# Second-layer attention mask moved from the Tensor engine to the Vector engine; identity and −0.5 constants shared by both passes; FFN prologue loads and waits regrouped

A Trainium2 kernel in raw Bass, reviewed for correctness before it was run.

## The reference

~~~python
import numpy as np
import jax
import jax.numpy as jnp
def _softmax(x, axis=-1):
    return jax.nn.softmax(x, axis=axis)
def _gelu(x):
    return jax.nn.gelu(x, approximate=True)
def _silu(x):
    return jax.nn.silu(x)
def _sigmoid(x):
    return jax.nn.sigmoid(x)
def _layernorm(x, axis=-1, eps=1e-05):
    m = jnp.mean(x, axis=axis, keepdims=True)
    v = jnp.var(x, axis=axis, keepdims=True)
    return (x - m) / jnp.sqrt(v + eps)
def _scatter_add(tgt, idx, src, axis=0):
    return tgt.at[idx].add(src)
def _segment_sum(src, seg, n):
    return jax.ops.segment_sum(src, seg, n)
kernel_name = 'mk_adj_preln_d1_adj_r2_35d757'
def setup_inputs(seed: int=0):
    np.random.seed(seed)
    _w = jnp.asarray
    def _rec_inputs():
        import jax
        import jax.numpy as jnp
        _gk = jax.random.key(seed)
        x = 1.444e-06 + 0.02 * jax.random.normal(jax.random.fold_in(_gk, 1), (64, 128, 512), jnp.float32)
        _w = (1.0 + jnp.arange(128, dtype=jnp.float32)) ** (-0.5)
        _w = _w / _w.mean()
        _pij = jnp.clip(0.03125 * _w[:, None] * _w[None, :], 0.0, 1.0)
        _a = jax.random.uniform(jax.random.fold_in(_gk, 2), (64, 128, 128)) < _pij
        _a = jnp.logical_or(_a, jnp.eye(128, dtype=bool))
        _af = _a.astype(jnp.float32)
        adj = _af
        return (x, adj)
    x, adj = _rec_inputs()
    def _L0_gnn_setup():
        import jax, jax.numpy as jnp
        import numpy as np
        B, N, D, H = (4, 1024, 512, 8)
        HD = D // H
        SCALE = HD ** (-0.5)
        LN_EPS = 1e-05
        def _lin(x, w, b):
            return x @ w.T + b
        def _ln(x, g, b):
            m = x.mean(-1, keepdims=True)
            v = ((x - m) ** 2).mean(-1, keepdims=True)
            return (x - m) / jnp.sqrt(v + LN_EPS) * g + b
        def _attn(q, k, v, mask):
            Bq, Nt, _ = q.shape
            Ns = k.shape[1]
            qh = q.reshape(Bq, Nt, H, HD).transpose(0, 2, 1, 3)
            kh = k.reshape(Bq, Ns, H, HD).transpose(0, 2, 1, 3)
            vh = v.reshape(Bq, Ns, H, HD).transpose(0, 2, 1, 3)
            scores = jnp.einsum('bhid,bhjd->bhij', qh, kh) * SCALE
            scores = jnp.where(mask[:, None] > 0, scores, -jnp.inf)
            w = jax.nn.softmax(scores, axis=-1)
            out = jnp.einsum('bhij,bhjd->bhid', w, vh)
            return out.transpose(0, 2, 1, 3).reshape(Bq, Nt, D)
        key = jax.random.key(seed)
        ks = jax.random.split(key, 16)
        pe = jax.random.normal(ks[0], (B, N, D), jnp.float32) * 0.02
        inc = jax.random.randint(ks[1], (B, N, N), 0, 2).astype(jnp.float32)
        inc = jnp.maximum(inc, jnp.eye(N, dtype=jnp.float32)[None])
        def w(k, o, i):
            return jax.random.normal(k, (o, i), jnp.float32) / np.sqrt(i)
        inp = {'prompt_embeddings': pe, 'incidence_matrix': inc, 'n2e_q_w': w(ks[2], D, D), 'n2e_q_b': jnp.zeros((D,), jnp.float32), 'n2e_k_w': w(ks[3], D, D), 'n2e_k_b': jnp.zeros((D,), jnp.float32), 'n2e_v_w': w(ks[4], D, D), 'n2e_v_b': jnp.zeros((D,), jnp.float32), 'e2n_q_w': w(ks[5], D, D), 'e2n_q_b': jnp.zeros((D,), jnp.float32), 'e2n_k_w': w(ks[6], D, D), 'e2n_k_b': jnp.zeros((D,), jnp.float32), 'e2n_v_w': w(ks[7], D, D), 'e2n_v_b': jnp.zeros((D,), jnp.float32), 'norm1_g': jnp.ones((D,), jnp.float32), 'norm1_b': jnp.zeros((D,), jnp.float32), 'norm2_g': jnp.ones((D,), jnp.float32), 'norm2_b': jnp.zeros((D,), jnp.float32), 'norm3_g': jnp.ones((D,), jnp.float32), 'norm3_b': jnp.zeros((D,), jnp.float32), 'ffn_w1': w(ks[8], 4 * D, D), 'ffn_b1': jnp.zeros((4 * D,), jnp.float32), 'ffn_w2': w(ks[9], D, 4 * D), 'ffn_b2': jnp.zeros((D,), jnp.float32)}
        return inp
    _L0_gnn_all = _L0_gnn_setup()
    _L0_gnn_in = {k: v for k, v in _L0_gnn_all.items() if k in ('n2e_q_w', 'n2e_q_b', 'n2e_k_w', 'n2e_k_b', 'n2e_v_w', 'n2e_v_b', 'e2n_q_w', 'e2n_q_b', 'e2n_k_w', 'e2n_k_b', 'e2n_v_w', 'e2n_v_b', 'norm1_g', 'norm1_b', 'norm2_g', 'norm2_b', 'norm3_g', 'norm3_b', 'ffn_w1', 'ffn_b1', 'ffn_w2', 'ffn_b2')}
    del _L0_gnn_all
    return {'x': x, 'adj': adj, 'L0_gnn_n2e_q_w': _L0_gnn_in['n2e_q_w'], 'L0_gnn_n2e_q_b': _L0_gnn_in['n2e_q_b'], 'L0_gnn_n2e_k_w': _L0_gnn_in['n2e_k_w'], 'L0_gnn_n2e_k_b': _L0_gnn_in['n2e_k_b'], 'L0_gnn_n2e_v_w': _L0_gnn_in['n2e_v_w'], 'L0_gnn_n2e_v_b': _L0_gnn_in['n2e_v_b'], 'L0_gnn_e2n_q_w': _L0_gnn_in['e2n_q_w'], 'L0_gnn_e2n_q_b': _L0_gnn_in['e2n_q_b'], 'L0_gnn_e2n_k_w': _L0_gnn_in['e2n_k_w'], 'L0_gnn_e2n_k_b': _L0_gnn_in['e2n_k_b'], 'L0_gnn_e2n_v_w': _L0_gnn_in['e2n_v_w'], 'L0_gnn_e2n_v_b': _L0_gnn_in['e2n_v_b'], 'L0_gnn_norm1_g': _L0_gnn_in['norm1_g'], 'L0_gnn_norm1_b': _L0_gnn_in['norm1_b'], 'L0_gnn_norm2_g': _L0_gnn_in['norm2_g'], 'L0_gnn_norm2_b': _L0_gnn_in['norm2_b'], 'L0_gnn_norm3_g': _L0_gnn_in['norm3_g'], 'L0_gnn_norm3_b': _L0_gnn_in['norm3_b'], 'L0_gnn_ffn_w1': _L0_gnn_in['ffn_w1'], 'L0_gnn_ffn_b1': _L0_gnn_in['ffn_b1'], 'L0_gnn_ffn_w2': _L0_gnn_in['ffn_w2'], 'L0_gnn_ffn_b2': _L0_gnn_in['ffn_b2']}
def reference(x, adj, L0_gnn_n2e_q_w, L0_gnn_n2e_q_b, L0_gnn_n2e_k_w, L0_gnn_n2e_k_b, L0_gnn_n2e_v_w, L0_gnn_n2e_v_b, L0_gnn_e2n_q_w, L0_gnn_e2n_q_b, L0_gnn_e2n_k_w, L0_gnn_e2n_k_b, L0_gnn_e2n_v_w, L0_gnn_e2n_v_b, L0_gnn_norm1_g, L0_gnn_norm1_b, L0_gnn_norm2_g, L0_gnn_norm2_b, L0_gnn_norm3_g, L0_gnn_norm3_b, L0_gnn_ffn_w1, L0_gnn_ffn_b1, L0_gnn_ffn_w2, L0_gnn_ffn_b2):
    import jax
    import jax.numpy as jnp
    def _L0_gnn_ref(prompt_embeddings, incidence_matrix, n2e_q_w, n2e_q_b, n2e_k_w, n2e_k_b, n2e_v_w, n2e_v_b, e2n_q_w, e2n_q_b, e2n_k_w, e2n_k_b, e2n_v_w, e2n_v_b, norm1_g, norm1_b, norm2_g, norm2_b, norm3_g, norm3_b, ffn_w1, ffn_b1, ffn_w2, ffn_b2):
        import jax, jax.numpy as jnp
        import numpy as np
        B, N, D, H = (4, 1024, 512, 8)
        HD = D // H
        SCALE = HD ** (-0.5)
        LN_EPS = 1e-05
        def _lin(x, w, b):
            return x @ w.T + b
        def _ln(x, g, b):
            m = x.mean(-1, keepdims=True)
            v = ((x - m) ** 2).mean(-1, keepdims=True)
            return (x - m) / jnp.sqrt(v + LN_EPS) * g + b
        def _attn(q, k, v, mask):
            Bq, Nt, _ = q.shape
            Ns = k.shape[1]
            qh = q.reshape(Bq, Nt, H, HD).transpose(0, 2, 1, 3)
            kh = k.reshape(Bq, Ns, H, HD).transpose(0, 2, 1, 3)
            vh = v.reshape(Bq, Ns, H, HD).transpose(0, 2, 1, 3)
            scores = jnp.einsum('bhid,bhjd->bhij', qh, kh) * SCALE
            scores = jnp.where(mask[:, None] > 0, scores, -jnp.inf)
            w = jax.nn.softmax(scores, axis=-1)
            out = jnp.einsum('bhij,bhjd->bhid', w, vh)
            return out.transpose(0, 2, 1, 3).reshape(Bq, Nt, D)
        pe = prompt_embeddings
        n2e_mask = incidence_matrix.transpose(0, 2, 1)
        eq = _lin(pe, n2e_q_w, n2e_q_b)
        nk = _lin(pe, n2e_k_w, n2e_k_b)
        nv = _lin(pe, n2e_v_w, n2e_v_b)
        edge_features = _attn(eq, nk, nv, n2e_mask)
        edge_features = _ln(edge_features + pe, norm1_g, norm1_b)
        nq = _lin(pe, e2n_q_w, e2n_q_b)
        ek = _lin(edge_features, e2n_k_w, e2n_k_b)
        ev = _lin(edge_features, e2n_v_w, e2n_v_b)
        node_updates = _attn(nq, ek, ev, incidence_matrix)
        node_features = _ln(pe + node_updates, norm2_g, norm2_b)
        h = jax.nn.gelu(_lin(node_features, ffn_w1, ffn_b1), approximate=False)
        out = _ln(node_features + _lin(h, ffn_w2, ffn_b2), norm3_g, norm3_b)
        return out
    h = jnp.maximum(_layernorm(x, axis=-1), 0.0)
    x = x + _L0_gnn_ref(h, adj, L0_gnn_n2e_q_w, L0_gnn_n2e_q_b, L0_gnn_n2e_k_w, L0_gnn_n2e_k_b, L0_gnn_n2e_v_w, L0_gnn_n2e_v_b, L0_gnn_e2n_q_w, L0_gnn_e2n_q_b, L0_gnn_e2n_k_w, L0_gnn_e2n_k_b, L0_gnn_e2n_v_w, L0_gnn_e2n_v_b, L0_gnn_norm1_g, L0_gnn_norm1_b, L0_gnn_norm2_g, L0_gnn_norm2_b, L0_gnn_norm3_g, L0_gnn_norm3_b, L0_gnn_ffn_w1, L0_gnn_ffn_b1, L0_gnn_ffn_w2, L0_gnn_ffn_b2)
    return x
_drawn_inputs = setup_inputs
def setup_inputs(seed=0):
    import zlib
    import numpy as np
    out = dict(_drawn_inputs(seed))
    spreads = {'L0_gnn_n2e_q_b': (0.0, 0.597),
     'L0_gnn_n2e_k_b': (0.0, 0.8),
     'L0_gnn_n2e_v_b': (0.0, 0.1),
     'L0_gnn_e2n_q_b': (0.0, 0.1),
     'L0_gnn_e2n_k_b': (0.0, 0.8),
     'L0_gnn_e2n_v_b': (0.0, 0.1),
     'L0_gnn_norm1_g': (1.0, 0.2),
     'L0_gnn_norm1_b': (0.0, 0.1),
     'L0_gnn_norm2_g': (1.0, 0.2),
     'L0_gnn_norm2_b': (0.0, 0.1),
     'L0_gnn_norm3_g': (1.0, 0.2),
     'L0_gnn_norm3_b': (0.0, 0.1),
     'L0_gnn_ffn_b1': (0.0, 0.1),
     'L0_gnn_ffn_b2': (0.0, 0.1)}
    factors = {}
    for name, (base, spread) in spreads.items():
        noise = np.random.default_rng([zlib.crc32(name.encode()), seed]).standard_normal(out[name].shape)
        drawn = base * np.exp(spread * noise) if base else spread * noise
        out[name] = jnp.asarray(drawn.astype(out[name].dtype))
    for name, factor in factors.items():
        out[name] = (out[name] * factor).astype(out[name].dtype)
    return out
~~~

## The kernel before

This version passed the check below.

Parts that the change does not touch are left out, as marked.

~~~python
from contextlib import ExitStack
import concourse.bass as bass
from concourse import mybir
F32 = mybir.dt.float32
F32R = mybir.dt.float32r
BF16 = mybir.dt.bfloat16
ALU = mybir.AluOpType
ACT = mybir.ActivationFunctionType
AX = mybir.AxisListType
P = 128
D = 512
KT = D // P
H = 8
HD = D // H
HU = H // 2
HV = HD + 1
GB = 4
R = GB * P
DF = 2048
FT = DF // P
LN_EPS = 1e-5
SCALE = HD ** -0.5
MASKED = -1e30
UNITS = 4 * GB
TILES = 24
PRO_TILES = 12
TILE_KIND = ([("q2", 0), ("q2", 1), ("q2", 2), ("ev", 0), ("q2", 3), ("ev", 1), ("ev", 2)]
             + [("ek", m) for m in range(KT)] + [("ev", 3)]
             + [(w, m) for m in range(KT) for w in ("q", "k")] + [("v", b) for b in range(GB)])
TILE_OF = {k: t for t, k in enumerate(TILE_KIND)}
HALVES_L0 = (1,) * 8
HALVES_L1 = (3,) * 8
TRANSPOSES = 8
# ... lines 34 to 131 left out
    eng.wait_ge(sem, value)
def wait_alone(eng, sem, value):
    if isinstance(value, int) and value <= 0:
        return
    eng.wait_ge(sem, value)
    eng.nop(nofuse=True)
def attention_pass(nc, x, adj, w, cols, rows_in, n2):
    ngroups = x.shape[0] // GB
    W_ORDER = ["q", "k", "v", "q2", "ek", "ev"]
    COL = {"q": 0, "k": 1, "q2": 2, "ek": 3, "g1": 4, "b1": 5}
    x_v = x.rearrange("(g b) p d -> g b p d", b=GB)
    n2_v = n2.rearrange("(g b) p d -> g b p d", b=GB)
    adj_v = adj.rearrange("(g b) i j -> g i b j", b=GB)
# ... lines 145 to 149 left out
    with ctx:
        def sb(name, shape, dt=F32):
            return ctx.enter_context(nc.sbuf_tensor(name, shape, dt))
        def sem(name):
            return ctx.enter_context(nc.semaphore(name))
# ... lines 155 to 163 left out
        prob = [sb(f"prob{i}", [P, HU * P]) for i in range(2)]
        probT = sb("probT", [P, HU * P])
        bias_row = {"v": sb("bias_v", [P, D]), "ev": sb("bias_ev", [P, D])}
        col = sb("col", [P, 6, KT])
        adj_in = sb("adj_in", [P, GB, P])
        mask = sb("mask", [P, GB, P], BF16)
        ident = sb("ident", [P, P])
        ident_b = sb("ident_b", [P, P], BF16)
        neg_half = sb("neg_half", [P, 1])
        peak = sb("peak", [P, 2, HU])
        recip = sb("recip", [P, 2, HU])
        st_row, st_x = sb("st_row", [P, GB, 6]), sb("st_x", [P, 2, 6])
        mv_row, mv_x = sb("mv_row", [P, GB, 2]), sb("mv_x", [P, 2, 2])
        var_row, var_x = sb("var_row", [P, 1]), sb("var_x", [P, 1])
        ln_row = sb("ln_row", [P, GB, 2])
        ln_next, ln_cur = sb("ln_next", [P, GB, 2]), sb("ln_cur", [P, GB, 2])
        bank = [ctx.enter_context(nc.psum_tensor(f"bank{i}", [P, 512], F32)) for i in range(8)]
        ps_scores, ps_tile, ps_av = bank[0:2], bank[2:4], bank[4:6]
        ps_probT, ps_turn = bank[6], bank[7]
        s_const = sem("s_const")
        s_ident0, s_ident = sem("s_ident0"), sem("s_ident")
        s_ones = sem("s_ones")
        s_stage = [sem(f"s_stage{i}") for i in range(2)]
        s_matvec = sem("s_matvec")
        s_bias = sem("s_bias")
        s_fold = sem("s_fold")
        s_whi, s_wlo = sem("s_whi"), sem("s_wlo")
        s_adj = sem("s_adj")
        s_mask = sem("s_mask")
        s_xin = [sem(f"s_xin{i}") for i in range(2)]
        s_xfirst = [sem(f"s_xfirst{i}") for i in range(2)]
        s_hin = [sem(f"s_hin{i}") for i in range(2)]
        s_hagain = sem("s_hagain")
        s_scores, s_peak, s_shift, s_exp = sem("s_scores"), sem("s_peak"), sem("s_shift"), sem("s_exp")
        s_pt, s_pt_evac = sem("s_pt"), sem("s_pt_evac")
        s_av, s_recip, s_norm, s_add = sem("s_av"), sem("s_recip"), sem("s_norm"), sem("s_add")
# ... lines 200 to 211 left out
        def wait_tile(eng, g, t):
            wait(eng, s_evac[t % 2], (PRO_TILES + TILES * g) // 2 + t // 2 + 1 if isinstance(g, int)
                 else g * (TILES // 2) + (PRO_TILES // 2 + t // 2 + 1))
        def parity_heads(ap, par):
            return ap.rearrange("p (j two d) -> p two j d", two=2, d=HD)[:, par]
        def run_groups(eng, body):
# ... lines 218 to 223 left out
        def _(sp):
# ... lines 225 to 228 left out
            def load_adj(g):
                src = adj_v[g] if isinstance(g, int) else adj_v[bass.ds(g, 1)].rearrange("o i b j -> (o i) b j")
                sp.dma_start(adj_in[:, :, :], src).then_inc(s_adj, 16)
            def store_n2(g, b):
                wait_alone(sp, s_store[(b - 1) % GB], (g + (1 if b else 0)) * 16)
# ... lines 234 to 239 left out
            for i, k in enumerate(W_ORDER):
# ... lines 241 to 243 left out
                if i == 1:
                    sp.dma_start(col[:, :, :], cols).then_inc(s_const, 16)
                    for kk, src in zip(("v", "ev"), rows_in):
                        sp.dma_start(bias_row[kk][:, :], src.partition_broadcast(P)).then_inc(s_const, 16)
                    load_adj(0)
            sp.wait_ge(s_turn, 4)
            load_h(0, 0)
            def body(g, first, last):
                for step in steps_of_group(first, last):
# ... lines 253 to 259 left out
                    elif step[0] == "load_h":
                        layer, b = step[1:]
                        unit = 8 * layer + 2 * b - 3
                        wait_alone(sp, s_add, g * UNITS + unit + 1 if not (first and unit < 0) else 0)
                        load_h(g + 1 if layer == 2 else g, b)
                    elif step[0] == "load_adj":
                        wait_alone(sp, s_mask, g * GB + GB)
                        load_adj(g + 1)
                    elif step[0] == "apply" and step[1] != 0:
                        gg, b = (g if step[1] == 1 else g - 1), step[2]
                        wait_alone(sp, s_apply, gg * 8 + 4 + b + 1)
                        store_n2(gg, b)
            run_groups(sp, body)
# ... lines 273 to 278 left out
        def _(pool):
            nc.gpsimd.memset(ident[:, :], 0.0).then_inc(s_ident0, 1)
            nc.gpsimd.memset(ident_b[:, :], 0.0).then_inc(s_ident0, 1)
            nc.gpsimd.memset(neg_half[:, :], -0.5).then_inc(s_ident0, 1)
            pool.wait_ge(s_ident0, 3)
            for m in (ident, ident_b):
                nc.gpsimd.affine_select(out=m[:, :], in_=m[:, :], compare_op=ALU.not_equal, fill=1.0,
                                        base=0, pattern=[[-1, P]], channel_multiplier=1).then_inc(s_ident, 1)
            def make_mask(g, b):
                wait_alone(pool, s_adj, g * 16 + 16)
                nc.gpsimd.tensor_scalar(mask[:, b, :], adj_in[:, b, :], 0.0, MASKED, ALU.is_le, ALU.mult).then_inc(s_mask, 1)
            def norm_factors(n, mv, var, rstd, shift, s_mv, s_var, s_rstd, s_ln):
                wait_alone(pool, s_mv, n + 1)
                nc.gpsimd.tensor_scalar(var[:, :], mv[:, 1:2], LN_EPS, None, ALU.add).then_inc(s_var, 1)
                pool.wait_ge(s_var, n + 1)
                nc.gpsimd.tensor_tensor(rstd, var[:, :], neg_half[:, :], ALU.pow).then_inc(s_rstd, 1)
                wait_alone(pool, s_rstd, n + 1)
                nc.gpsimd.tensor_scalar(shift, mv[:, 0:1], rstd, -1.0, ALU.mult, ALU.mult).then_inc(s_ln, 1)
            def ln_x(n, b):
                norm_factors(n, mv_x[:, b % 2, :], var_x, ln_next[:, b, 0:1], ln_next[:, b, 1:2],
                             s_mv_x, s_var_x, s_rstd_x, s_ln_x)
            def ln_rows(n, b):
                if not (isinstance(n, int) and n < 2):
                    wait_alone(pool, s_apply, n - 1)
                norm_factors(n, mv_row[:, b, :], var_row, ln_row[:, b, 0:1], ln_row[:, b, 1:2],
                             s_mv_row, s_var_row, s_rstd_row, s_ln_row)
# ... lines 305 to 307 left out
                make_mask(0, b)
            def body(g, first, last):
                for step in steps_of_group(first, last):
                    if step[0] == "mask":
                        b = step[2]
                        gg = g + step[1]
                        wait_alone(pool, s_scores, (gg - 1) * UNITS + 8 + 2 * b + 2)
                        make_mask(gg, b)
                    elif step[0] == "ln_x":
                        b = step[1]
                        wait_alone(pool, s_keep, g + 1)
                        ln_x(g * GB + (GB + b), b)
                    elif step[0] == "ln_row":
                        ln_rows(g * 8 + 4 * step[1] + step[2], step[2])
                    elif step[0] == "add_h":
                        u = step[1]
                        b, par = (u % 8) // 2, u % 2
                        n = g * UNITS + u
                        pool.wait_ge(s_norm, n + 1)
                        pool.wait_ge(s_hagain, g * 8 + u // 2 + 1)
                        out = parity_heads(row[b][:, :], par)
                        nc.gpsimd.tensor_tensor(out, out, parity_heads(h_row[b % 2][:, :], par), ALU.add).then_inc(s_add, 1)
            run_groups(pool, body)
            n = ngroups * UNITS - 1
            pool.wait_ge(s_norm, n + 1)
            out = parity_heads(row[3][:, :], 1)
            nc.gpsimd.tensor_tensor(out, out, parity_heads(h_row[1][:, :], 1), ALU.add).then_inc(s_add, 1)
            ln_rows(ngroups * 8 - 1, 3)
        @block.scalar
        def _(act):
            def relu_x(n, b, rows=x_row):
                act.wait_ge(s_ln_x, n + 1)
                nc.scalar.activation(rows[b % 2][:, :], rows[b % 2][:, :], ACT.Relu, bias=ln_next[:, b, 1:2],
                                     scale=ln_next[:, b, 0:1]).then_inc(s_relu, 1)
            def turn_hi(no, kind, b):
                dst = hT_hi if kind == "h" else eT_hi
                wait(act, s_turn, no + 1)
                nc.scalar.activation(dst[:, :, b * P:(b + 1) * P], ps_turn[:, :].rearrange("p (k r) -> p k r", k=KT),
                                     ACT.Copy).then_inc(s_turn_hi, 1)
            def split_hi(i):
                if i < 4:
                    act.wait_ge(s_stage[i % 2], 16 * (i // 2 + 1))
                else:
                    act.wait_ge(s_fold, i - 3)
                nc.scalar.activation(w_hi[W_ORDER[i]][:, :, :], (proj["q2"], proj["ek"])[i % 2][:, :, :],
                                     ACT.Copy).then_inc(s_whi, 1)
            def evac(no, t):
                kind, m = TILE_KIND[t]
                if kind in ("v", "ev"):
                    return
                wait(act, s_tile, no + 1)
                nc.scalar.activation(proj[kind][:, m, :], ps_tile[t % 2][:, :], ACT.Identity,
                                     bias=col[:, COL[kind], m:m + 1]).then_inc(s_evac[t % 2], 1)
            def keep():
                nc.scalar.activation(ln_cur[:, :, :], ln_next[:, :, :], ACT.Copy).then_inc(s_keep, 1)
            def apply(n, b):
                act.wait_ge(s_ln_row, n + 1)
                nc.scalar.activation(row[b][:, :], row[b][:, :], ACT.Identity, bias=ln_row[:, b, 1:2],
                                     scale=ln_row[:, b, 0:1]).then_inc(s_apply, 1)
# ... lines 367 to 373 left out
            keep()
            act.wait_ge(s_const, 48)
            for t in range(TILES - PRO_TILES, TILES):
                evac(t - PRO_TILES, t)
# ... lines 378 to 381 left out
            def pt_evac(n, u):
                act.wait_ge(s_pt, n + 1)
                nc.scalar.activation(probT[:, :], ps_probT[:, :], ACT.Copy).then_inc(s_pt_evac, 1)
            def body(g, first, last):
                for step in steps_of_group(first, last):
                    if step[0] == "pt_evac":
                        pt_evac(g * UNITS + step[1], step[1] % UNITS)
                    elif step[0] == "h_again":
                        layer, b = step[1:]
                        act.wait_ge(s_hin[b % 2], g * 64 + 16 * (2 * layer + b // 2 + 1))
                        act.wait_ge(s_keep, g + 1)
                        nc.scalar.activation(h_row[b % 2][:, :], h_row[b % 2][:, :], ACT.Relu, bias=ln_cur[:, b, 1:2],
                                             scale=ln_cur[:, b, 0:1]).then_inc(s_hagain, 1)
# ... lines 395 to 414 left out
        def _(dve):
            for k in ("v", "ev"):
                last_ones = nc.vector.memset(val[k][:, :, :, HD:HV], 1.0).then_inc(s_ones, 1)
            def stats(n, src, st, mv, s_bn, s_mv):
                nc.vector.bn_stats(st, src).then_inc(s_bn, 1)
                wait_alone(dve, s_bn, n + 1)
                nc.vector.bn_aggr(mv, st).then_inc(s_mv, 1)
            def ln_x(g, n, b, rows=x_row):
                if rows is h_row:
# ... lines 424 to 437 left out
            def split_lo(i):
                k = W_ORDER[i]
                stage = (proj["q2"], proj["ek"])[i % 2]
                if i >= 4:
                    dve.wait_ge(s_stage[i % 2], 16 * (i // 2 + 1))
                    dve.wait_ge(s_matvec, i - 3)
                    if k == "ek":
                        nc.vector.tensor_tensor(col[:, COL["ek"], :], ps_av[0][:, 0:KT], col[:, COL["ek"], :],
                                                ALU.add).then_inc(s_bias, 1)
                    else:
                        nc.vector.tensor_tensor(bias_row["ev"][:, :], ps_av[1][:, :], bias_row["ev"][:, :],
                                                ALU.add).then_inc(s_bias, 1)
                    for t in range(KT):
                        folded = nc.vector.tensor_scalar(stage[:, t, :], stage[:, t, :], col[:, COL["g1"], t:t + 1],
# ... lines 452 to 456 left out
            def evac(no, t):
# ... lines 458 to 461 left out
                nc.vector.tensor_tensor(val[kind][:, b, :, 0:HD], ps_tile[t % 2][:, :].rearrange("p (h d) -> p h d", h=H),
                                        bias_row[kind][:, :].rearrange("p (h d) -> p h d", h=H),
                                        ALU.add).then_inc(s_evac[t % 2], 1)
            for b in range(GB):
                ln_x(0, b, b, x_row if b < 2 else h_row)
            for b in range(GB):
                turn_lo(b, "h", b)
            for i in range(4):
                split_lo(i)
            dve.wait_ge(s_const, 48)
            split_lo(4)
            for b in range(GB):
# ... lines 474 to 477 left out
            def normalise(g, n, u):
                layer, b, par = (u % UNITS) // 8, (u % 8) // 2, u % 2
                dve.wait_ge(s_av, n + 1)
                src = ps_av[par][:, 0:HU * HV].rearrange("p (j d) -> p j d", d=HV)
                nc.vector.reciprocal(recip[:, par, :], src[:, :, HD]).then_inc(s_recip, 1)
                if par == 0 and layer == 0:
                    wait(dve, s_store[b], g * 16)
# ... lines 485 to 487 left out
                nc.vector.tensor_tensor(parity_heads(row[b][:, :], par), src[:, :, 0:HD],
                                        recip[:, par, :].unsqueeze(2).broadcast_to([P, HU, HD]), ALU.mult).then_inc(s_norm, 1)
            def body(g, first, last):
                for step in steps_of_group(first, last):
                    if step[0] == "shift":
                        u = step[1]
                        n = g * UNITS + u
                        src = ps_scores[u % 2][:, :].rearrange("p (j k) -> p j k", j=HU)
                        dve.wait_ge(s_scores, n + 1)
                        nc.vector.tensor_reduce(peak[:, u % 2, :], src, AX.X, ALU.max).then_inc(s_peak, 1)
                        if not (first and u < 2):
                            dve.wait_ge(s_pt, n - 1)
                        dve.wait_ge(s_peak, n + 1)
                        nc.vector.tensor_tensor(prob[u % 2][:, :].rearrange("p (j k) -> p j k", j=HU), src,
                                                peak[:, u % 2, :].unsqueeze(2).broadcast_to([P, HU, P]),
                                                ALU.subtract).then_inc(s_shift, 1)
                    elif step[0] == "norm":
                        normalise(g, g * UNITS + step[1], step[1])
                    elif step[0] == "evac":
                        evac(g * TILES + (PRO_TILES + step[1]), step[1])
# ... lines 508 to 518 left out
        def _(pe):
            def turn(no, src, ready, count):
                wait(pe, ready, count)
                wait(pe, s_turn_lo, no)
# ... lines 523 to 536 left out
                            lhsT = (w_hi if a == "hi" else w_lo)[kind][:, k, m * P:(m + 1) * P]
                            rhs = (hi if c == "hi" else lo)[:, k, :]
                        last = nc.tensor.matmul(ps_tile[t % 2][:, :], lhsT, rhs, start=(k == 0 and a + c == "hihi"),
                                                stop=(k == KT - 1 and a == "lo"))
                if part == 1:
                    last.then_inc(s_tile, 1)
            pe.wait_ge(s_ident, 2)
            for b in range(GB):
                turn(b, (x_row if b < 2 else h_row)[b % 2], s_relu, b + 1)
            pe.wait_ge(s_turn_lo, GB)
            def first_tiles(kinds):
                for t in range(TILES - PRO_TILES, TILES):
                    if TILE_KIND[t] in kinds:
# ... lines 550 to 552 left out
            first_tiles([(w_, m) for w_ in ("q", "k") for m in range(KT)])
            pe.wait_ge(s_const, 48)
            pe.wait_ge(s_stage[0], 48)
            for m in range(KT):
# ... lines 557 to 570 left out
            def transpose_probs(n, u):
                pe.wait_ge(s_exp, n + 1)
                wait(pe, s_pt_evac, n)
                for j in range(HU):
                    last = nc.tensor.transpose(ps_probT[:, j * P:(j + 1) * P], prob[u % 2][:, j * P:(j + 1) * P], ident[:, :])
                last.then_inc(s_pt, 1)
            def attend(g, n, u):
                layer, b, par = (u % UNITS) // 8, (u % 8) // 2, u % 2
# ... lines 579 to 589 left out
            def body(g, first, last):
                for step in steps_of_group(first, last):
                    if step[0] == "scores":
# ... lines 593 to 599 left out
                        if layer == 0 and u == 0:
                            wait_tile(pe, g - 1, TILE_OF[("q", 3)])
                            wait_tile(pe, g - 1, TILE_OF[("k", 3)])
                        if layer == 1 and u == 8:
                            wait_tile(pe, g, TILE_OF[("ek", 3)])
                            wait_tile(pe, g, TILE_OF[("ek", 2)])
                        every = (lambda ap: ap.unsqueeze(1).broadcast_to([P, HU, P]))
                        out = ps_scores[u % 2]
                        if layer == 0:
                            nc.tensor.matmul(out[:, :], mask[:, b, :], every(ident_b[:, :]), start=True, stop=False)
                        else:
                            nc.tensor.matmul(out[:, :], ident_b[:, :], every(mask[:, b, :]), start=True, stop=False)
                        q, k = (proj["q"], proj["k"]) if layer == 0 else (proj["q2"], proj["ek"])
                        half = slice(HD * par, HD * (par + 1))
                        for j in range(HU):
                            mm = nc.tensor.matmul(out[:, j * P:(j + 1) * P], q[half, j, b * P:(b + 1) * P],
                                                  k[half, j, b * P:(b + 1) * P], start=False, stop=(j == HU - 1))
                        mm.then_inc(s_scores, 1)
                    elif step[0] == "pt":
                        transpose_probs(g * UNITS + step[1], step[1] % UNITS)
                    elif step[0] == "av":
                        attend(g, g * UNITS + step[1], step[1] % UNITS)
                    elif step[0] == "half":
# ... lines 623 to 636 left out
            attend(ngroups - 1, ngroups * UNITS - 1, UNITS - 1)
def ffn_steps(g_first, g_last, prep):
    out = []
    for t in range(FT):
# ... lines 641 to 658 left out
        if t == FT - 2 and g_first and not g_last:
            out.extend([("load_n2", b) for b in range(GB)])
        if not g_last:
            at = (8, 10, 12, 14) if not g_first else (15, 15, 15, 15)
            out.extend([("turn", b) for b in range(GB) if at[b] == t])
    return out
def ffn_pass(nc, n2, x, w1, w2, cols, rows_in, out):
    cols_n, cols_b = cols
    ngroups = x.shape[0] // GB
    x_v = x.rearrange("(g b) p d -> g b p d", b=GB)
    n2_v = n2.rearrange("(g b) p d -> g b p d", b=GB)
    out_v = out.rearrange("(g b) p d -> g b p d", b=GB)
    w1_v = w1.rearrange("(k p) (t n) -> t p k n", p=P, n=P)
# ... lines 672 to 677 left out
    with ctx:
        def sb(name, shape, dt=F32):
            return ctx.enter_context(nc.sbuf_tensor(name, shape, dt))
        def sem(name):
            return ctx.enter_context(nc.semaphore(name))
# ... lines 683 to 690 left out
        act_lo = [sb(f"act_lo{i}", [P, R], F32R) for i in range(2)]
        gain2, shift2 = sb("gain2", [P, D]), sb("shift2", [P, D])
        gain3, shift3 = sb("gain3", [P, D]), sb("shift3", [P, D])
        bias_down = act_f[1]
        col = sb("fcol", [P, 2, KT])
        bias_up = sb("bias_up", [P, FT])
        ident = sb("fident", [P, P])
        neg_half = sb("fneg_half", [P, 1])
        st = sb("fst", [P, 2, 6])
        mv = sb("fmv", [P, 2, 2])
        var = sb("fvar", [P, 1])
        ln = sb("fln", [P, 2, 2])
        bank = [ctx.enter_context(nc.psum_tensor(f"fbank{i}", [P, 512], F32)) for i in range(8)]
        ps_up, ps_down, ps_turn, ps_vec = bank[0:2], bank[2:6], bank[6], bank[7]
        s_const = sem("f_const")
        s_ident0, s_ident = sem("f_ident0"), sem("f_ident")
        s_shift2 = sem("f_shift2")
        s_w1in = [sem(f"f_w1in{i}") for i in range(2)]
        s_w2in = [sem(f"f_w2in{i}") for i in range(2)]
        s_matvec, s_bias, s_fold = sem("f_matvec"), sem("f_bias"), sem("f_fold")
        s_whi, s_wlo = sem("f_whi"), sem("f_wlo")
        s_n2in = [sem(f"f_n2in{b}") for b in range(GB)]
# ... lines 713 to 733 left out
        def _(sp):
            def load_n2(g, par, b):
                sp.dma_start(n_row[par][:, b, :], graph(n2_v, g, b)).then_inc(s_n2in[b], 16)
            def load_x(g, b):
                sp.dma_start(x_res[b][:, :], graph(x_v, g, b)).then_inc(s_xin[b], 16)
            def load_weights(t):
                if t >= 2:
                    sp.wait_ge(s_wlo, 2 * (t - 1))
                sp.dma_start(stage1[t % 2], w1_v[t]).then_inc(s_w1in[t % 2], 16)
                sp.dma_start(stage2[t % 2], w2_v[t]).then_inc(s_w2in[t % 2], 16)
            def store(g, par, b):
                wait_alone(sp, s_out, g * GB + (b + 1))
                sp.dma_start(graph(out_v, g, b), n_row[par][:, b, :]).then_inc(s_store[b], 16)
            for b in range(GB):
                load_n2(0, 0, b)
                if b == 0:
                    sp.dma_start(col[:, :, :], cols_n).then_inc(s_const, 16)
                    sp.dma_start(bias_up[:, :], cols_b).then_inc(s_const, 16)
                    load_weights(0)
                    load_weights(1)
            for dst, src in zip((gain2[:, :], shift2[:, :], bias_down[:, :], gain3[:, :], shift3[:, :]), rows_in):
                sp.dma_start(dst, src.partition_broadcast(P)).then_inc(s_const, 16)
            def body(g, par, first, last):
                for step in ffn_steps(first, last, first):
                    if step[0] == "prep":
                        load_weights(step[1])
                    elif step[0] == "load_n2":
                        b = step[1]
# ... lines 762 to 772 left out
            for b in range(GB):
                store(ngroups - 1, 1, b)
            for b in range(GB):
                sp.wait_ge(s_store[b], 16 * ngroups)
        @block.gpsimd
        def _(pool):
            nc.gpsimd.memset(ident[:, :], 0.0).then_inc(s_ident0, 1)
            nc.gpsimd.memset(neg_half[:, :], -0.5).then_inc(s_ident0, 1)
            pool.wait_ge(s_ident0, 2)
            nc.gpsimd.affine_select(out=ident[:, :], in_=ident[:, :], compare_op=ALU.not_equal, fill=1.0,
                                    base=0, pattern=[[-1, P]], channel_multiplier=1).then_inc(s_ident, 1)
            pool.wait_ge(s_const, 16 * 7)
            nc.gpsimd.tensor_tensor(shift2[:, :], shift2[:, :], bias_down[:, :], ALU.add).then_inc(s_shift2, 1)
            pool.wait_ge(s_shift2, 1)
            def residual(n, par, b):
                pool.wait_ge(s_turn, n + 1)
                nc.gpsimd.tensor_tensor(n_row[par][:, b, :], n_row[par][:, b, :], gain2[:, :], ALU.mult).then_inc(s_gain, 1)
                pool.wait_ge(s_gain, n + 1)
                nc.gpsimd.tensor_tensor(n_row[par][:, b, :], n_row[par][:, b, :], shift2[:, :], ALU.add).then_inc(s_res, 1)
            def finish(g, par, b):
                n = g * GB + b
                wait_alone(pool, s_mv, n + 1)
                nc.gpsimd.tensor_scalar(var[:, :], mv[:, b % 2, 1:2], LN_EPS, None, ALU.add).then_inc(s_var, 1)
                pool.wait_ge(s_var, n + 1)
                if not (isinstance(g, int) and n < 2):
                    pool.wait_ge(s_apply, n - 1)
                nc.gpsimd.tensor_tensor(ln[:, b % 2, 0:1], var[:, :], neg_half[:, :], ALU.pow).then_inc(s_rstd, 1)
                wait_alone(pool, s_rstd, n + 1)
                nc.gpsimd.tensor_scalar(ln[:, b % 2, 1:2], mv[:, b % 2, 0:1], ln[:, b % 2, 0:1], -1.0,
                                        ALU.mult, ALU.mult).then_inc(s_ln, 1)
            def shift_x(g, b):
                pool.wait_ge(s_xin[b], g * 16 + 16)
                nc.gpsimd.tensor_tensor(x_res[b][:, :], x_res[b][:, :], shift3[:, :], ALU.add).then_inc(s_xb, 1)
            def add_x(g, par, b):
                n = g * GB + b
                pool.wait_ge(s_gain3, n + 1)
                pool.wait_ge(s_xb, n + 1)
                nc.gpsimd.tensor_tensor(n_row[par][:, b, :], n_row[par][:, b, :], x_res[b][:, :], ALU.add).then_inc(s_out, 1)
            for b in range(GB):
                residual(b, 0, b)
# ... lines 813 to 829 left out
        def _(act):
            def turn_hi(n, par, b):
                act.wait_ge(s_turn, n + 1)
                nc.scalar.activation(nT_hi[par][:, :, b * P:(b + 1) * P], ps_turn[:, :].rearrange("p (k r) -> p k r", k=KT),
                                     ACT.Copy).then_inc(s_turn_hi, 1)
            def prep_hi(t):
                act.wait_ge(s_fold, t + 1)
                nc.scalar.activation(w1_hi[:, :, t * P:(t + 1) * P], stage1[t % 2], ACT.Copy).then_inc(s_whi, 1)
                act.wait_ge(s_w2in[t % 2], 16 * (t // 2 + 1))
                nc.scalar.activation(w2_hi[:, t, :], stage2[t % 2], ACT.Copy).then_inc(s_whi, 1)
            def apply(n, par, b):
                act.wait_ge(s_ln, n + 1)
                nc.scalar.activation(n_row[par][:, b, :], n_row[par][:, b, :], ACT.Identity, bias=ln[:, b % 2, 1:2],
                                     scale=ln[:, b % 2, 0:1]).then_inc(s_apply, 1)
            act.wait_ge(s_const, 16 * 7)
            for b in range(GB):
                turn_hi(b, 0, b)
                if b < 2:
                    prep_hi(b)
            def body(g, par, first, last):
                for step in ffn_steps(first, last, first):
                    if step[0] == "gelu":
                        t = step[1]
                        n = g * FT + t
                        act.wait_ge(s_up, n + 1)
                        if first and t < 2:
                            act.wait_ge(s_shift2, 1)
                        else:
                            act.wait_ge(s_act, n - 1)
                        if first:
                            act.wait_ge(s_bias, t + 1)
                        nc.scalar.activation(act_f[t % 2][:, :], ps_up[t % 2][:, :], ACT.Gelu,
                                             bias=bias_up[:, t:t + 1]).then_inc(s_gelu, 1)
                    elif step[0] == "prep":
                        prep_hi(step[1])
# ... lines 865 to 872 left out
        def _(dve):
            def turn_lo(n, par, b):
                dve.wait_ge(s_turn_hi, n + 1)
                nc.vector.tensor_tensor(nT_lo[par][:, :, b * P:(b + 1) * P], ps_turn[:, :].rearrange("p (k r) -> p k r", k=KT),
                                        nT_hi[par][:, :, b * P:(b + 1) * P].bitcast(F32), ALU.subtract).then_inc(s_turn_lo, 1)
            def prep(t):
                dve.wait_ge(s_matvec, t + 1)
                nc.vector.tensor_tensor(bias_up[:, t:t + 1], ps_vec[:, t:t + 1], bias_up[:, t:t + 1], ALU.add).then_inc(s_bias, 1)
                nc.vector.tensor_tensor(stage1[t % 2], stage1[t % 2], col[:, 0, :].unsqueeze(2).broadcast_to([P, KT, P]),
                                        ALU.mult).then_inc(s_fold, 1)
# ... lines 883 to 888 left out
            def stats(g, n, par, b):
                if not (isinstance(n, int) and n < 2):
                    dve.wait_ge(s_ln, n - 1)
                dve.wait_ge(s_sum, n + 1)
                nc.vector.bn_stats(st[:, b % 2, :], n_row[par][:, b, :]).then_inc(s_bn, 1)
                wait_alone(dve, s_bn, n + 1)
                nc.vector.bn_aggr(mv[:, b % 2, :], st[:, b % 2, :]).then_inc(s_mv, 1)
            def add_residual(g, par, b):
                n = g * GB + b
                dve.wait_ge(s_down, g * (FT * GB) + ((FT - 1) * GB + b + 1))
                dve.wait_ge(s_res, n + 1)
                nc.vector.tensor_tensor(n_row[par][:, b, :], ps_down[b][:, :], n_row[par][:, b, :], ALU.add).then_inc(s_sum, 1)
            def gain(n, par, b):
                dve.wait_ge(s_apply, n + 1)
                nc.vector.tensor_tensor(n_row[par][:, b, :], n_row[par][:, b, :], gain3[:, :], ALU.mult).then_inc(s_gain3, 1)
            dve.wait_ge(s_const, 16 * 7)
            for b in range(GB):
                turn_lo(b, 0, b)
                if b < 2:
                    prep(b)
            def body(g, par, first, last):
                for step in ffn_steps(first, last, first):
                    if step[0] == "split":
                        t = step[1]
                        n = g * FT + t
                        dve.wait_ge(s_gelu, n + 1)
                        if not (first and t < 2):
                            dve.wait_ge(s_down, g * (FT * GB) + (t - 1) * GB)
                        nc.vector.tensor_copy(act_hi[t % 2][:, :], act_f[t % 2][:, :]).then_inc(s_act_hi, 1)
                        dve.wait_ge(s_act_hi, n + 1)
                        nc.vector.tensor_tensor(act_lo[t % 2][:, :], act_f[t % 2][:, :], act_hi[t % 2][:, :].bitcast(F32),
# ... lines 920 to 938 left out
        def _(pe):
            def turn(n, g, par, b):
# ... lines 941 to 944 left out
                last.then_inc(s_turn, 1)
            def prep(t):
                pe.wait_ge(s_w1in[t % 2], 16 * (t // 2 + 1))
                wait(pe, s_bias, t)
# ... lines 949 to 958 left out
                        pe.wait_ge(s_sum, g * GB + (b + 1 - GB))
                    sl = slice(b * P, (b + 1) * P)
                    for i, (a, c) in enumerate(((act_hi, w2_hi), (act_hi, w2_lo), (act_lo, w2_hi))):
                        mm = nc.tensor.matmul(ps_down[b][:, :], a[t % 2][:, sl], c[:, t, :], start=(t == 0 and i == 0),
                                              stop=(t == FT - 1 and i == 2))
                    mm.then_inc(s_down, 1)
            pe.wait_ge(s_ident, 1)
            pe.wait_ge(s_const, 16 * 7)
            for b in range(GB):
                turn(b, 0, 0, b)
                if b < 2:
                    prep(b)
            def body(g, par, first, last):
                for step in ffn_steps(first, last, first):
                    if step[0] == "up":
                        t = step[1]
                        n = g * FT + t
                        if not (first and t < 2):
# ... lines 977 to 997 left out
def kernel(**inputs):
# ... lines 999 to 1002 left out
    pre = "L0_gnn_"
    def col(name):
        return np.asarray(inputs[pre + name]).reshape(-1, P).T
    arrays = {"x": np.ascontiguousarray(inputs["x"]), "adj": np.ascontiguousarray(inputs["adj"])}
# ... lines 1007 to 1018 left out
    nc = _bacc.Bacc("TRN2", target_bir_lowering=False, num_devices=1)
    ap = {n: nc.dram_tensor(f"in_{n}", a.shape, _mybir.dt.from_np(a.dtype), kind="ExternalInput").ap()
          for n, a in arrays.items()}
    shape = tuple(inputs["x"].shape)
    n2 = nc.dram_tensor("n2_scratch", shape, _mybir.dt.float32, kind="Internal").ap()
    out = nc.dram_tensor("out_0", shape, _mybir.dt.float32, kind="ExternalOutput").ap()
    attention_pass(nc, ap["x"], ap["adj"], {k: ap[f"w_{k}"] for k, _ in weights}, ap["cols"],
                   tuple(ap[n] for n in rows[:2]), n2)
    ffn_pass(nc, n2, ap["x"], ap["ffn_w1"], ap["ffn_w2"], (ap["cols_norm2"], ap["cols_ffn_b1"]),
             tuple(ap[n] for n in rows[2:]), out)
    r = _run(nc, [{f"in_{n}": a for n, a in arrays.items()}], core_ids=[0])
    return r.results[0]["out_0"]
~~~

## The change

The change relieves the Tensor engine in the second attention layer. The additive mask is no longer accumulated into PSUM by an identity matmul; the Vector engine adds it while moving the scores from PSUM into `prob`, and a new semaphore `s_masked` guards reuse of the mask buffer. The identity matrix and the −0.5 column are built once, in the attention pass, so the FFN pass need not rebuild them. The FFN prologue loads all four row blocks first, transposes them without waiting for constants, and splits the constant loads over `s_const` and `s_rows` so that each engine waits only for the groups it reads from.

~~~diff
--- before.py
+++ after.py
@@ -134,9 +134,9 @@
     if isinstance(value, int) and value <= 0:
         return
     eng.wait_ge(sem, value)
     eng.nop(nofuse=True)
-def attention_pass(nc, x, adj, w, cols, rows_in, n2):
+def attention_pass(nc, ident, neg_half, s_shared, x, adj, w, cols, rows_in, n2):
     ngroups = x.shape[0] // GB
     W_ORDER = ["q", "k", "v", "q2", "ek", "ev"]
     COL = {"q": 0, "k": 1, "q2": 2, "ek": 3, "g1": 4, "b1": 5}
     x_v = x.rearrange("(g b) p d -> g b p d", b=GB)
@@ -166,11 +166,9 @@
         bias_row = {"v": sb("bias_v", [P, D]), "ev": sb("bias_ev", [P, D])}
         col = sb("col", [P, 6, KT])
         adj_in = sb("adj_in", [P, GB, P])
         mask = sb("mask", [P, GB, P], BF16)
-        ident = sb("ident", [P, P])
         ident_b = sb("ident_b", [P, P], BF16)
-        neg_half = sb("neg_half", [P, 1])
         peak = sb("peak", [P, 2, HU])
         recip = sb("recip", [P, 2, HU])
         st_row, st_x = sb("st_row", [P, GB, 6]), sb("st_x", [P, 2, 6])
         mv_row, mv_x = sb("mv_row", [P, GB, 2]), sb("mv_x", [P, 2, 2])
@@ -180,17 +178,18 @@
         bank = [ctx.enter_context(nc.psum_tensor(f"bank{i}", [P, 512], F32)) for i in range(8)]
         ps_scores, ps_tile, ps_av = bank[0:2], bank[2:4], bank[4:6]
         ps_probT, ps_turn = bank[6], bank[7]
         s_const = sem("s_const")
-        s_ident0, s_ident = sem("s_ident0"), sem("s_ident")
+        s_ident0 = sem("s_ident0")
         s_ones = sem("s_ones")
         s_stage = [sem(f"s_stage{i}") for i in range(2)]
         s_matvec = sem("s_matvec")
         s_bias = sem("s_bias")
         s_fold = sem("s_fold")
         s_whi, s_wlo = sem("s_whi"), sem("s_wlo")
         s_adj = sem("s_adj")
         s_mask = sem("s_mask")
+        s_masked = sem("s_masked")
         s_xin = [sem(f"s_xin{i}") for i in range(2)]
         s_xfirst = [sem(f"s_xfirst{i}") for i in range(2)]
         s_hin = [sem(f"s_hin{i}") for i in range(2)]
         s_hagain = sem("s_hagain")
@@ -282,9 +281,9 @@
             nc.gpsimd.memset(neg_half[:, :], -0.5).then_inc(s_ident0, 1)
             pool.wait_ge(s_ident0, 3)
             for m in (ident, ident_b):
                 nc.gpsimd.affine_select(out=m[:, :], in_=m[:, :], compare_op=ALU.not_equal, fill=1.0,
-                                        base=0, pattern=[[-1, P]], channel_multiplier=1).then_inc(s_ident, 1)
+                                        base=0, pattern=[[-1, P]], channel_multiplier=1).then_inc(s_shared, 1)
             def make_mask(g, b):
                 wait_alone(pool, s_adj, g * 16 + 16)
                 nc.gpsimd.tensor_scalar(mask[:, b, :], adj_in[:, b, :], 0.0, MASKED, ALU.is_le, ALU.mult).then_inc(s_mask, 1)
             def norm_factors(n, mv, var, rstd, shift, s_mv, s_var, s_rstd, s_ln):
@@ -310,9 +309,9 @@
                 for step in steps_of_group(first, last):
                     if step[0] == "mask":
                         b = step[2]
                         gg = g + step[1]
-                        wait_alone(pool, s_scores, (gg - 1) * UNITS + 8 + 2 * b + 2)
+                        wait_alone(pool, s_masked, (gg - 1) * 8 + 2 * b + 2)
                         make_mask(gg, b)
                     elif step[0] == "ln_x":
                         b = step[1]
                         wait_alone(pool, s_keep, g + 1)
@@ -493,13 +492,20 @@
                         u = step[1]
                         n = g * UNITS + u
                         src = ps_scores[u % 2][:, :].rearrange("p (j k) -> p j k", j=HU)
                         dve.wait_ge(s_scores, n + 1)
+                        dst = prob[u % 2][:, :].rearrange("p (j k) -> p j k", j=HU)
+                        if u >= 8:
+                            dve.wait_ge(s_pt, n - 1)
+                            nc.vector.tensor_tensor(dst, src, mask[:, (u - 8) // 2, :].unsqueeze(1).broadcast_to([P, HU, P]),
+                                                    ALU.add).then_inc(s_masked, 1)
+                            src = dst
+                            dve.wait_ge(s_masked, g * 8 + (u - 7))
                         nc.vector.tensor_reduce(peak[:, u % 2, :], src, AX.X, ALU.max).then_inc(s_peak, 1)
-                        if not (first and u < 2):
+                        if u < 8 and not (first and u < 2):
                             dve.wait_ge(s_pt, n - 1)
                         dve.wait_ge(s_peak, n + 1)
-                        nc.vector.tensor_tensor(prob[u % 2][:, :].rearrange("p (j k) -> p j k", j=HU), src,
+                        nc.vector.tensor_tensor(dst, src,
                                                 peak[:, u % 2, :].unsqueeze(2).broadcast_to([P, HU, P]),
                                                 ALU.subtract).then_inc(s_shift, 1)
                     elif step[0] == "norm":
                         normalise(g, g * UNITS + step[1], step[1])
@@ -539,9 +545,9 @@
                         last = nc.tensor.matmul(ps_tile[t % 2][:, :], lhsT, rhs, start=(k == 0 and a + c == "hihi"),
                                                 stop=(k == KT - 1 and a == "lo"))
                 if part == 1:
                     last.then_inc(s_tile, 1)
-            pe.wait_ge(s_ident, 2)
+            pe.wait_ge(s_shared, 2)
             for b in range(GB):
                 turn(b, (x_row if b < 2 else h_row)[b % 2], s_relu, b + 1)
             pe.wait_ge(s_turn_lo, GB)
             def first_tiles(kinds):
@@ -602,19 +608,18 @@
                             wait_tile(pe, g - 1, TILE_OF[("k", 3)])
                         if layer == 1 and u == 8:
                             wait_tile(pe, g, TILE_OF[("ek", 3)])
                             wait_tile(pe, g, TILE_OF[("ek", 2)])
-                        every = (lambda ap: ap.unsqueeze(1).broadcast_to([P, HU, P]))
                         out = ps_scores[u % 2]
                         if layer == 0:
-                            nc.tensor.matmul(out[:, :], mask[:, b, :], every(ident_b[:, :]), start=True, stop=False)
-                        else:
-                            nc.tensor.matmul(out[:, :], ident_b[:, :], every(mask[:, b, :]), start=True, stop=False)
+                            nc.tensor.matmul(out[:, :], mask[:, b, :], ident_b[:, :].unsqueeze(1).broadcast_to([P, HU, P]),
+                                             start=True, stop=False)
                         q, k = (proj["q"], proj["k"]) if layer == 0 else (proj["q2"], proj["ek"])
                         half = slice(HD * par, HD * (par + 1))
                         for j in range(HU):
                             mm = nc.tensor.matmul(out[:, j * P:(j + 1) * P], q[half, j, b * P:(b + 1) * P],
-                                                  k[half, j, b * P:(b + 1) * P], start=False, stop=(j == HU - 1))
+                                                  k[half, j, b * P:(b + 1) * P], start=(layer == 1),
+                                                  stop=(layer == 1 or j == HU - 1))
                         mm.then_inc(s_scores, 1)
                     elif step[0] == "pt":
                         transpose_probs(g * UNITS + step[1], step[1] % UNITS)
                     elif step[0] == "av":
@@ -661,9 +666,9 @@
         if not g_last:
             at = (8, 10, 12, 14) if not g_first else (15, 15, 15, 15)
             out.extend([("turn", b) for b in range(GB) if at[b] == t])
     return out
-def ffn_pass(nc, n2, x, w1, w2, cols, rows_in, out):
+def ffn_pass(nc, ident, neg_half, n2, x, w1, w2, cols, rows_in, out):
     cols_n, cols_b = cols
     ngroups = x.shape[0] // GB
     x_v = x.rearrange("(g b) p d -> g b p d", b=GB)
     n2_v = n2.rearrange("(g b) p d -> g b p d", b=GB)
@@ -693,18 +698,15 @@
         gain3, shift3 = sb("gain3", [P, D]), sb("shift3", [P, D])
         bias_down = act_f[1]
         col = sb("fcol", [P, 2, KT])
         bias_up = sb("bias_up", [P, FT])
-        ident = sb("fident", [P, P])
-        neg_half = sb("fneg_half", [P, 1])
         st = sb("fst", [P, 2, 6])
         mv = sb("fmv", [P, 2, 2])
         var = sb("fvar", [P, 1])
         ln = sb("fln", [P, 2, 2])
         bank = [ctx.enter_context(nc.psum_tensor(f"fbank{i}", [P, 512], F32)) for i in range(8)]
         ps_up, ps_down, ps_turn, ps_vec = bank[0:2], bank[2:6], bank[6], bank[7]
-        s_const = sem("f_const")
-        s_ident0, s_ident = sem("f_ident0"), sem("f_ident")
+        s_const, s_rows = sem("f_const"), sem("f_rows")
         s_shift2 = sem("f_shift2")
         s_w1in = [sem(f"f_w1in{i}") for i in range(2)]
         s_w2in = [sem(f"f_w2in{i}") for i in range(2)]
         s_matvec, s_bias, s_fold = sem("f_matvec"), sem("f_bias"), sem("f_fold")
@@ -745,15 +747,14 @@
                 wait_alone(sp, s_out, g * GB + (b + 1))
                 sp.dma_start(graph(out_v, g, b), n_row[par][:, b, :]).then_inc(s_store[b], 16)
             for b in range(GB):
                 load_n2(0, 0, b)
-                if b == 0:
-                    sp.dma_start(col[:, :, :], cols_n).then_inc(s_const, 16)
-                    sp.dma_start(bias_up[:, :], cols_b).then_inc(s_const, 16)
-                    load_weights(0)
-                    load_weights(1)
+            load_weights(0)
+            sp.dma_start(col[:, :, :], cols_n).then_inc(s_const, 16)
+            sp.dma_start(bias_up[:, :], cols_b).then_inc(s_const, 16)
+            load_weights(1)
             for dst, src in zip((gain2[:, :], shift2[:, :], bias_down[:, :], gain3[:, :], shift3[:, :]), rows_in):
-                sp.dma_start(dst, src.partition_broadcast(P)).then_inc(s_const, 16)
+                sp.dma_start(dst, src.partition_broadcast(P)).then_inc(s_rows, 16)
             def body(g, par, first, last):
                 for step in ffn_steps(first, last, first):
                     if step[0] == "prep":
                         load_weights(step[1])
@@ -775,14 +776,9 @@
             for b in range(GB):
                 sp.wait_ge(s_store[b], 16 * ngroups)
         @block.gpsimd
         def _(pool):
-            nc.gpsimd.memset(ident[:, :], 0.0).then_inc(s_ident0, 1)
-            nc.gpsimd.memset(neg_half[:, :], -0.5).then_inc(s_ident0, 1)
-            pool.wait_ge(s_ident0, 2)
-            nc.gpsimd.affine_select(out=ident[:, :], in_=ident[:, :], compare_op=ALU.not_equal, fill=1.0,
-                                    base=0, pattern=[[-1, P]], channel_multiplier=1).then_inc(s_ident, 1)
-            pool.wait_ge(s_const, 16 * 7)
+            pool.wait_ge(s_rows, 16 * 5)
             nc.gpsimd.tensor_tensor(shift2[:, :], shift2[:, :], bias_down[:, :], ALU.add).then_inc(s_shift2, 1)
             pool.wait_ge(s_shift2, 1)
             def residual(n, par, b):
                 pool.wait_ge(s_turn, n + 1)
@@ -840,13 +836,13 @@
             def apply(n, par, b):
                 act.wait_ge(s_ln, n + 1)
                 nc.scalar.activation(n_row[par][:, b, :], n_row[par][:, b, :], ACT.Identity, bias=ln[:, b % 2, 1:2],
                                      scale=ln[:, b % 2, 0:1]).then_inc(s_apply, 1)
-            act.wait_ge(s_const, 16 * 7)
             for b in range(GB):
                 turn_hi(b, 0, b)
-                if b < 2:
-                    prep_hi(b)
+            act.wait_ge(s_const, 32)
+            prep_hi(0)
+            prep_hi(1)
             def body(g, par, first, last):
                 for step in ffn_steps(first, last, first):
                     if step[0] == "gelu":
                         t = step[1]
@@ -900,13 +896,14 @@
                 nc.vector.tensor_tensor(n_row[par][:, b, :], ps_down[b][:, :], n_row[par][:, b, :], ALU.add).then_inc(s_sum, 1)
             def gain(n, par, b):
                 dve.wait_ge(s_apply, n + 1)
                 nc.vector.tensor_tensor(n_row[par][:, b, :], n_row[par][:, b, :], gain3[:, :], ALU.mult).then_inc(s_gain3, 1)
-            dve.wait_ge(s_const, 16 * 7)
             for b in range(GB):
                 turn_lo(b, 0, b)
-                if b < 2:
-                    prep(b)
+            dve.wait_ge(s_const, 32)
+            prep(0)
+            prep(1)
+            dve.wait_ge(s_rows, 16 * 5)
             def body(g, par, first, last):
                 for step in ffn_steps(first, last, first):
                     if step[0] == "split":
                         t = step[1]
@@ -961,14 +958,13 @@
                     for i, (a, c) in enumerate(((act_hi, w2_hi), (act_hi, w2_lo), (act_lo, w2_hi))):
                         mm = nc.tensor.matmul(ps_down[b][:, :], a[t % 2][:, sl], c[:, t, :], start=(t == 0 and i == 0),
                                               stop=(t == FT - 1 and i == 2))
                     mm.then_inc(s_down, 1)
-            pe.wait_ge(s_ident, 1)
-            pe.wait_ge(s_const, 16 * 7)
             for b in range(GB):
                 turn(b, 0, 0, b)
-                if b < 2:
-                    prep(b)
+            pe.wait_ge(s_const, 32)
+            prep(0)
+            prep(1)
             def body(g, par, first, last):
                 for step in ffn_steps(first, last, first):
                     if step[0] == "up":
                         t = step[1]
@@ -1021,10 +1017,12 @@
           for n, a in arrays.items()}
     shape = tuple(inputs["x"].shape)
     n2 = nc.dram_tensor("n2_scratch", shape, _mybir.dt.float32, kind="Internal").ap()
     out = nc.dram_tensor("out_0", shape, _mybir.dt.float32, kind="ExternalOutput").ap()
-    attention_pass(nc, ap["x"], ap["adj"], {k: ap[f"w_{k}"] for k, _ in weights}, ap["cols"],
+    with (nc.sbuf_tensor("ident", [P, P], F32) as ident, nc.sbuf_tensor("neg_half", [P, 1], F32) as neg_half,
+          nc.semaphore("s_shared") as s_shared):
+      attention_pass(nc, ident, neg_half, s_shared, ap["x"], ap["adj"], {k: ap[f"w_{k}"] for k, _ in weights}, ap["cols"],
                    tuple(ap[n] for n in rows[:2]), n2)
-    ffn_pass(nc, n2, ap["x"], ap["ffn_w1"], ap["ffn_w2"], (ap["cols_norm2"], ap["cols_ffn_b1"]),
+      ffn_pass(nc, ident, neg_half, n2, ap["x"], ap["ffn_w1"], ap["ffn_w2"], (ap["cols_norm2"], ap["cols_ffn_b1"]),
              tuple(ap[n] for n in rows[2:]), out)
     r = _run(nc, [{f"in_{n}": a for n, a in arrays.items()}], core_ids=[0])
     return r.results[0]["out_0"]
~~~

## The check

The check is the build for the chip, then a run in the instruction-level simulator with its race detector on. The run must end, and the outputs must be finite and agree with the reference within bounds. The ways it can end:

A. it passes
B. a data race: two accesses to the same memory (SBUF, PSUM or DRAM) that nothing orders, a PSUM bank conflict among them
C. a semaphore race: a wait that different increments can meet, or an increment or clear that is not ordered with a wait and can change what the wait sees
D. deadlock or hang: instructions wait on each other for ever, whether the build finds the cycle, the simulator stops, or the run times out
E. NaN or inf turns up in an output or on the way
F. wrong values: finite, but they differ from the reference by more than the check allows
G. a read of memory that was never written or still holds another tile's data, or an access out of bounds
H. the build refuses the kernel: no space, an operand or instruction that the hardware rules do not allow, or a check of the builder such as low-precision accumulation
I. the chip stops the program with an error

## The review, before the run

**Mask buffer.** Pool writes `mask`, PE reads it in layer 0, and DVE now reads it in layer 1. The visible DVE code has no wait on `s_mask`. It waits `s_scores, n + 1`, which PE raises after the layer-0 scores of the same graph, and those already consumed the mask, so write-before-read holds transitively.

For reuse, Pool waits `s_masked, (gg - 1) * 8 + 2 * b + 2`. Units 8+2b and 9+2b of group gg−1 bring the count to exactly that. For b=3 it is (gg−1)·8+8, all eight adds. The layer-0 PE reads are covered because DVE had waited on later scores. For gg=0 the value is at most 0 and `wait_alone` drops it.

**DVE chain for u ≥ 8.** The add writes `prob[u % 2]` after `dve.wait_ge(s_pt, n - 1)`, so the transposes of unit n−2 are done. The maximum reads it after `s_masked >= g * 8 + (u - 7)`; u=8 gives g·8+1 and u=15 gives g·8+8, both exact. The subtraction is in place with identical patterns and waits for `s_peak`. The score bank is read before `s_shift`, so a PE guard based on `s_shift` or a later event still covers it.

**PSUM flags.** In layer 1 each of four matmuls has `start` and `stop` true on its own 128 columns. Each start clears the bank's written bits but keeps the data (the Trainium skill, "PSUM — Partial Sum Buffer"), and nothing accumulates afterwards. Layer 0 keeps one start for the whole bank. Row halves follow `par` and banks follow `u % 2`, so a bank sees one row half in layer 1.

**Layout and numerics.** The old product of `ident_b` with `mask` put row i on partitions and column k on the free axis. The broadcast `mask[:, (u - 8) // 2, :]` does the same. One operand is PSUM fp32 and the other SBUF bf16, and the output is fp32 in SBUF. Only one tensor input is in PSUM. The masked value stays near −1e30 and `exp` turns it into 0; the diagonal keeps each row non-empty.

**Deadlock.** Pool now waits for a DVE step rather than a PE step. It could cycle if a mask step preceded, in Pool's list, an `add_h` that DVE needs before that add. The step list is not shown. `gg = g + step[1]` suggests that some mask steps spill into the next group, placing them after unit 9+2b has been shifted. This is the place that deserves the least trust.

**Shared constants.** Pool raises `s_shared` twice, for `ident` and `ident_b`, and PE waits for 2 in the attention pass. FFN PE reads `ident` later on the same engine. `neg_half` is written and read by Pool, with `s_ident0 >= 3` between. The outer `with` keeps both allocated through both passes, and total space is essentially unchanged.

**FFN counts.** `s_const` receives 2×16 = 32, and PE, ACT and DVE wait for 32 before `prep`. `s_rows` receives 5×16 = 80. Pool waits for it before `shift2`, and DVE before the body that uses `gain3`. `bias_down` aliases `act_f[1]`; ACT's first two GELUs wait for `s_shift2`, which follows Pool's read, so dropping ACT's wait for 112 exposes nothing. `bias_up` reaches ACT through `s_bias`.

**FFN order.** PE, ACT and DVE run turns 0 to 3 and then prep 0 and 1, consistently. The turn handshake is `s_turn`, `s_turn_hi`, `s_turn_lo`, with no dependency on `prep`. PE `prep(1)` waits for `s_bias` 1, which DVE gives early in `prep(0)`. SP issues all these loads without a wait. Pool's residual waits for `s_turn` before overwriting `n_row`. No cycle results.

**Names.** Every visible use of the removed `s_ident`, FFN `s_ident0` and `every` was changed. The six-space body under `with` is consistent.

Chances: A 0.82, B 0.05, C 0.01, D 0.04, E 0.01, F 0.02, G 0.01, H 0.03, I 0.01.

Forecast: A

## The result

The version passed the check.

## Why

The run ended with finite values within bounds and no reported race. The lines below account for that.

**Score flags.** Layer 0 still opens a bank with one matmul over `out[:, :]` that has `start=True`, and its four products use `start=(layer == 1)`, which is false there, so they add to the mask. Layer 1 has no mask matmul, so each product starts its own 128 columns. Each start clears the bank's written bits but keeps the data of the other columns (the Trainium skill, "PSUM — Partial Sum Buffer"). That is harmless because nothing accumulates in layer 1 afterwards. With `start=True` in layer 0 as well, each product would have replaced its mask columns. With `start=False` in layer 1, products could have been added to an earlier unit's scores. Neither was run.

**`prob` in layer 1.** The masked add now writes `prob[u % 2]` before the maximum, and the guard moved up with it. `dve.wait_ge(s_pt, n - 1)` stands before the add and means that units 0 to n−2 have been transposed, including the last user of that buffer. Whether the add could overwrite probabilities still being read with the guard left in its old place after the reduction rests on PE's step order, which is omitted (not run).

**Same-engine dependencies.** The reduction reads what the add wrote, behind `dve.wait_ge(s_masked, g * 8 + (u - 7))`. Units 8 to 15 give 8g+1 to 8g+8, one per add. The subtraction waits for `s_peak` and works in place over identical patterns.

**Mask reuse.** The old wait on `s_scores` would no longer prove that the last reader was done, since DVE reads `mask` after the scores exist. The new wait, `(gg - 1) * 8 + 2 * b + 2`, is reached by the adds of units 8+2b and 9+2b, the two layer-1 readers of graph b's mask. One less would not ask for the second add (not run). The first write reaches DVE through PE's layer-0 use and `s_scores`; PE's own wait on the mask is not in the printed lines and is inferred.

**Shared constants.** `ident` and `neg_half` are opened in a `with` around both passes, so the FFN pass cannot allocate over them. PE waits for `s_shared` 2 before its first transpose. Pool waits for `s_ident0` 3 before any `pow`.

**FFN constants.** `s_const` gets 2×16 = 32 and `s_rows` gets 5×16 = 80; the waits ask for exactly these. `bias_down` is `act_f[1]`, so the first GELU into that buffer must follow both the load and Pool's read. `act.wait_ge(s_shift2, 1)` gives that for t < 2, because Pool raises `s_shift2` after waiting for 80. DVE waits for 80 before the body that uses `gain3`.

**FFN prologue order.** PE, ACT and DVE all run turns 0 to 3 and then prep 0 and 1. The visible turn waits do not depend on a prep, so they form no cycle with it; part of PE's `turn` is omitted.

**What is not settled.** `steps_of_group`, PE's guard on reuse of the score banks, and the boundary between the passes are omitted. That Pool's later mask wait causes no cycle rests on the run having ended, not on a visible line. Nothing shown says whether the change made the kernel faster.

## On a chip

The pass says nothing about time: the new add reads a PSUM and an SBUF operand, and no timing is shown. The value of `exp` near −1e30 on silicon is also not shown. The Trainium skill, "ScalarE: Activation LUTs", gives a measured 0 for −Inf only, though the mask constant is the same as before the change.

## The review in hindsight

The forecast was right. The deciding step was counting `s_masked` against both of its waits: 8+2b and 9+2b bring it to Pool's value, and u=8 to u=15 give g·8+1 to g·8+8. With that went the note that the `s_pt` wait now precedes the first write of `prob`. The alias of `bias_down` with `act_f[1]` was also found and closed by `s_shift2`, a place where dropping the wait for 112 could have exposed a race.

One step was stated more firmly than the printed code allows. "so write-before-read holds transitively" needs a wait by PE on `s_mask` before the layer-0 matmul, and no such wait is in the printed lines; it was inferred. The possible cycle through Pool was rightly named as the least trusted place and left with a small chance, since the step list is not visible and the printed code could not close it.

## What to carry to other kernels

When work moves from one engine to another, find every wait that stood for the old reader's completion and make it cover the new reader as well as any reads that the old engine keeps, with the count worked out per trip. When a buffer gains an earlier write, its reuse guard must move up to that write, unless a wait already before that write covers the last reader. When an opening matmul is removed, recheck the start flag of each matmul that used to accumulate on it. When one semaphore is split, recount both totals and look for buffers that alias a load's destination.
